# A change to a kernel

A Trainium2 kernel in raw Bass. Each change is traced through the code before it is run; then its result is given, and at the end why.

## The inputs

From the reference program:

~~~python
kernel_name = 'mk_macaron_d1_jaxref_r8_b2c473'
_drawn_inputs = setup_inputs
def setup_inputs(seed: int=0):
    np.random.seed(seed)
    _w = jnp.asarray
    def _L0_attn_setup():
        import jax, jax.numpy as jnp
        import numpy as np
        HIDDEN = 512
        HEAD_DIM = 128
        N_Q_HEADS = 32
        N_KV_HEADS = 8
        SLIDING_WINDOW = 128
        ROPE_THETA = 10000.0
        BATCH, SEQ = (1, 256)
        def _rope(t, pos):
            d = t.shape[-1]
            half = d // 2
            inv_freq = ROPE_THETA ** (-jnp.arange(half, dtype=jnp.float32) / half)
            ang = pos[:, None].astype(jnp.float32) * inv_freq[None, :]
            cos = jnp.cos(ang)[None, :, None, :]
            sin = jnp.sin(ang)[None, :, None, :]
            t1, t2 = (t[..., :half], t[..., half:])
            return jnp.concatenate([t1 * cos - t2 * sin, t1 * sin + t2 * cos], axis=-1)
        key = jax.random.key(seed)
        ks = jax.random.split(key, 5)
        w_scale = HIDDEN ** (-0.5)
        return {'x': jax.random.normal(ks[0], (BATCH, SEQ, HIDDEN), jnp.float32), 'wq': jax.random.normal(ks[1], (HIDDEN, N_Q_HEADS * HEAD_DIM), jnp.float32) * w_scale, 'wk': jax.random.normal(ks[2], (HIDDEN, N_KV_HEADS * HEAD_DIM), jnp.float32) * w_scale, 'wv': jax.random.normal(ks[3], (HIDDEN, N_KV_HEADS * HEAD_DIM), jnp.float32) * w_scale, 'wo': jax.random.normal(ks[4], (N_Q_HEADS * HEAD_DIM, HIDDEN), jnp.float32) * w_scale}
    _L0_attn_in = _L0_attn_setup()
    def _L0_ffn_setup():
        import jax, jax.numpy as jnp
        import numpy as np
        B, S, D, O, E, R = (2, 512, 512, 512, 8, 16)
        TOP_K = 2
        SCALING = 32.0 / 16.0
        key = jax.random.key(seed)
        k = jax.random.split(key, 6)
        x = jax.random.normal(k[0], (B, S, D), dtype=jnp.float32)
        W_base = jax.random.normal(k[1], (O, D), dtype=jnp.float32) * 0.02
        b_base = jax.random.normal(k[2], (O,), dtype=jnp.float32) * 0.02
        W_router = jax.random.normal(k[3], (E, D), dtype=jnp.float32) * 0.01
        lora_A = jax.random.normal(k[4], (E, R, D), dtype=jnp.float32) * (1.0 / np.sqrt(D))
        lora_B = jax.random.normal(k[5], (E, O, R), dtype=jnp.float32) * 0.02
        return {'x': x, 'W_base': W_base, 'b_base': b_base, 'W_router': W_router, 'lora_A': lora_A, 'lora_B': lora_B}
    _L0_ffn_in = _L0_ffn_setup()
    _d = {'L0_attn_x': _L0_attn_in['x'], 'L0_attn_wq': _L0_attn_in['wq'], 'L0_attn_wk': _L0_attn_in['wk'], 'L0_attn_wv': _L0_attn_in['wv'], 'L0_attn_wo': _L0_attn_in['wo'], 'L0_ffn_W_base': _L0_ffn_in['W_base'], 'L0_ffn_b_base': _L0_ffn_in['b_base'], 'L0_ffn_W_router': _L0_ffn_in['W_router'], 'L0_ffn_lora_A': _L0_ffn_in['lora_A'], 'L0_ffn_lora_B': _L0_ffn_in['lora_B']}
    _x0 = _d['L0_attn_x']
    _d['L0_attn_x'] = jax.random.normal(jax.random.fold_in(jax.random.key(seed), 1), (4, 256, 512), dtype=_x0.dtype)
    del _x0
    return _d
def setup_inputs(seed=0):
    import zlib
    import numpy as np
    out = dict(_drawn_inputs(seed))
    spreads = {}
    factors = {}
    for name, (base, spread) in spreads.items():
        noise = np.random.default_rng([zlib.crc32(name.encode()), seed]).standard_normal(out[name].shape)
        drawn = base * np.exp(spread * noise) if base else spread * noise
        out[name] = jnp.asarray(drawn.astype(out[name].dtype))
    for name, factor in factors.items():
        out[name] = (out[name] * factor).astype(out[name].dtype)
    return out
~~~

## The kernel

This version passes the check below. Parts that the changes do not touch are left out, as marked.

~~~python
from contextlib import ExitStack
import numpy as np
import concourse.bass as bass
import concourse.mybir as mybir
from concourse.alu_op_type import AluOpType as ALU
F32 = mybir.dt.float32
F32R = mybir.dt.float32r
I32 = mybir.dt.int32
ACT = mybir.ActivationFunctionType
P = 128
BATCH, SEQ, HID = 4, 256, 512
TOK = BATCH * SEQ
NT = TOK // P
KT = HID // P
HEADS, KV, DH = 32, 8, 128
G = HEADS // KV
WINDOW = 128
EXPERTS, RANK, OUT = 8, 16, 512
ER = EXPERTS * RANK
ARW = ER + EXPERTS
# ... lines 21 to 29 left out
RING = 5
# ... lines 31 to 34 left out
PASSES = ((0, 0), (0, 1), (1, 0))
assert WINDOW == P and SEQ == 2 * P and OUT == HID and G * DH == HID
def constants():
    ident = np.eye(P, dtype=np.float32)
# ... lines 39 to 50 left out
def macaron(nc, x_in, wq, wk, wv, wo, w_base, b_base, w_router, lora_a, lora_b, ident_in, mask_in, rope_in, out):
    ctx = ExitStack()
    with ctx:
        def sb(name, shape, dt=F32):
            return ctx.enter_context(nc.sbuf_tensor(name, shape, dt))
        def sem(name):
            return ctx.enter_context(nc.semaphore(name))
        x = sb("x", [P, NT, HID])
        xnT = [sb(f"xnT_{s}", [P, KT, TOK], F32R) for s in ("hi", "lo")]
        ident = sb("ident", [P, P])
        mask = sb("mask", [P, 3 * P])
        rope = sb("rope", [P, 4, SEQ])
        half_bias = sb("half_bias", [P, OUT])
        ar = [sb(f"ar_{s}", [P, KT, ARW], F32R) for s in ("hi", "lo")]
        lb = [sb(f"lb_{s}", [P, OUT], F32R) for s in ("hi", "lo")]
        raw = sb("raw", [P, RING, HID])
        wq_s = [sb(f"wq_{s}", [P, KT, G * DH], F32R) for s in ("hi", "lo")]
        wk_s = [sb(f"wk_{s}", [P, KT, DH], F32R) for s in ("hi", "lo")]
        wv_s = [sb(f"wv_{s}", [P, KT, DH], F32R) for s in ("hi", "lo")]
        wo_s = [sb(f"wo_{s}", [P, G, HID], F32R) for s in ("hi", "lo")]
        q = [sb(f"q_{s}", [P, 2, G, HALF], F32R) for s in ("hi", "lo")]
        k_both = sb("k_hi_lo", [P, 2, 2, HALF], F32R)
        k = [k_both[:, s, :, :] for s in range(2)]
        v = [sb(f"v_{s}", [P, 2, HT, DH], F32R) for s in ("hi", "lo")]
        swap = sb("swap", [P, 2, HID])
        rot = sb("rot", [P, 2, HID])
        sm = sb("sm", [P, 2, 3 * P])
        prob = sb("prob", [P, 2, 3 * P])
        pT = [sb(f"pT_{s}", [P, 3, G, P], F32R) for s in ("hi", "lo")]
        oT = [sb(f"oT_{s}", [P, 2, 2, G, P], F32R) for s in ("hi", "lo")]
# ... lines 81 to 85 left out
        stats = sb("stats", [P, NT, 6])
        mv = sb("mv", [P, NT, 2])
        var = sb("var", [P, NT])
        rstd = sb("rstd", [P, NT])
# ... lines 90 to 92 left out
        esub = sb("esub", [P, 2, 8])
        ebuf = sb("ebuf", [P, 2, 2, 16])
# ... lines 95 to 100 left out
        ones_b = prob[:, :, :].rearrange("p a c -> p (a c)")
        b_stage, ones = ones_b[0:1, 0:OUT], ones_b[0:1, OUT:OUT + P]
        wb = [q[s][:, 0, :, :] for s in range(2)]
# ... lines 104 to 110 stand in the diff
        la_landed, lbr_landed, b_landed = sem("lora_a_landed"), sem("lora_b_landed"), sem("bias_landed")
# ... lines 112 to 118 stand in the diff
        ht_done, hthi_done, htlo_done = sem("hT_done"), sem("hT_hi"), sem("hT_lo")
        out_done, x_out = sem("ffn_out_done"), sem("ffn_x_done")
        stored = sem("stored")
        raw_landed = [sem(f"raw_landed{i}") for i in range(RING)]
        conv_hi, conv_lo, wo_lo = sem("w_hi_done"), sem("w_lo_done"), sem("wo_lo_done")
        a_done, a_free = sem("proj_done"), sem("proj_bank_read")
        vcopy_done, vt_done = sem("vT_copied"), sem("v_transposed")
        swap_done, t2_done, sum_done = sem("swap_done"), sem("sin_done"), sem("rope_sum_done")
        qhi_done, qlo_done, vhi_done = sem("qk_hi"), sem("qk_lo"), sem("v_hi")
        part_done = sem("part_scores_done")
        s_done, min_done, exp_done = sem("scores_done"), sem("min_done"), sem("exp_done")
        rinv_done, norm_done = sem("rinv_done"), sem("norm_done")
        t_done, pthi_done, ptlo_done = sem("pT_done"), sem("pT_hi"), sem("pT_lo")
        pv_done, othi_done, otlo_done = sem("pv_done"), sem("oT_hi"), sem("oT_lo")
        c_done, x_added = sem("wo_done"), sem("attn_x_done")
# ... lines 134 to 157 left out
        def _(sp):
            sp.dma_start(ident[:, :], ident_in).then_inc(ident_landed, 16)
# ... lines 160 to 165 stand in the diff
                sp.dma_start(raw[:, slot, :] if len(src.shape) == 2 else
                             raw[:, slot, :].rearrange("p (t n) -> p t n", t=KT), src).then_inc(raw_landed[slot], 16)
# ... lines 168 to 171 left out
            def group(g, last):
# ... lines 173 to 175 left out
                for kind, i in order:
# ... lines 177 to 182 left out
                    elif kind == "q":
                        if i < WO_POOL:
                            sp.wait_ge(conv_lo, wo_lo_pool(g, i))
                        else:
                            sp.wait_ge(wo_lo, wo_lo_dve(g, i))
                        off, src = 5 + i, wq_src(g + 1, i)
                    else:
# ... lines 190 to 202 stand in the diff
            with sp.Fori(1, KV - 1) as g:
                group(g, False)
            group(KV - 1, True)
            sp.wait_ge(kept, 32)
            sp.wait_ge(s_done, SLOTS * (2 * KV - 1))
# ... lines 208 to 210 left out
            for t in range(NT):
                sp.wait_ge(x_out, NT + t + 1)
                sp.dma_start(ov[:, t, :], x[:, t, :]).then_inc(stored, 16)
            sp.wait_ge(stored, 16 * NT)
        @block.gpsimd
        def _(pool):
# ... lines 217 to 229 stand in the diff
                if len(hi.shape) == 3:
                    src = src.rearrange("p (t n) -> p t n", t=KT)
                nc.gpsimd.tensor_tensor(lo, src, hi.bitcast(F32), ALU.subtract).then_inc(conv_lo, 1)
# ... lines 233 to 238 left out
            def rope_sum(j, m):
                r = 5 * j + m
                pool.wait_ge(t2_done, r + 1)
                pool.wait_ge(a_free, 6 * j + m + 1)
                nc.gpsimd.tensor_tensor(rot[:, m % 2, :], rot[:, m % 2, :], swap[:, m % 2, :],
                                        ALU.add).then_inc(sum_done, 1)
            def rope_lo(j, m, par):
                r = 5 * j + m
                hi = k[0][:, par, :] if m == 0 else q[0][:, par, m - 1, :]
                lo = k[1][:, par, :] if m == 0 else q[1][:, par, m - 1, :]
                pool.wait_ge(qhi_done, r + 1)
                nc.gpsimd.tensor_tensor(lo, rot[:, m % 2, :], hi.bitcast(F32), ALU.subtract).then_inc(qlo_done, 1)
            def weights(g, hf, s, last):
# ... lines 252 to 256 left out
                if hf == 0 and s == 7 and not last:
                    for i in range(KT):
                        split_lo(wq_pos(g + 1, i), (6 + 5 + i) % RING, wq_s[0][:, i, :], wq_s[1][:, i, :])
                if hf == 1 and s == 2 and not last:
                    split_lo(wv_pos(g + 1), (6 + 9) % RING, wv_s[0][:, :, :], wv_s[1][:, :, :])
            def group(g, last):
# ... lines 263 to 337 stand in the diff
                if len(dst.shape) == 3:
                    src = src.rearrange("p (t n) -> p t n", t=KT)
                nc.scalar.activation(dst, src, ACT.Copy).then_inc(conv_hi, 1)
# ... lines 341 to 365 left out
            def rope_hi(j, m, par):
                r = 5 * j + m
                hi = k[0][:, par, :] if m == 0 else q[0][:, par, m - 1, :]
                act.wait_ge(sum_done, r + 1)
                wait(act, s_done, SLOTS * (j - 1))
                nc.scalar.activation(hi, rot[:, m % 2, :], ACT.Copy).then_inc(qhi_done, 1)
# ... lines 372 to 380 left out
            def softmax_exp(u, s):
                act.wait_ge(min_done, u + 1)
                wait(act, t_done, u - 1)
                for i, (lo, hi) in enumerate(((0, P), (P, 3 * P))):
                    last = nc.scalar.activation(prob[:, s % 2, lo:hi], sm[:, s % 2, lo:hi], ACT.Exp,
                                                bias=nmax[:, s % 2, i:i + 1], scale=-1.0,
# ... lines 387 to 393 left out
            def o_hi(beta, par):
                for i in range(2):
                    act.wait_ge(pv_done, 2 * beta + i + 1)
                    wait(act, c_done, 2 * (beta - 1))
                    nc.scalar.activation(oT[0][:, par, i, :, :], O[i][:, :].rearrange("p (h n) -> p h n", h=G),
                                         ACT.Copy).then_inc(othi_done, 1)
            def group(g, first, last):
                for hf in range(2):
                    for s in range(SLOTS):
                        u, beta, b = 16 * g + 8 * hf + s, 4 * g + 2 * hf + s // G, s // G
                        start = first and hf == 0
# ... lines 405 to 414 stand in the diff
                            rope_swap(2 * g + hf + 1, m)
                        if s % G == 1 and not (start and b == 0):
# ... lines 417 to 436 stand in the diff
                group(g, False, False)
# ... lines 438 to 444 stand in the diff
            def then(ins):
# ... lines 446 to 460 stand in the diff
                then(nc.vector.tensor_scalar(y.bitcast(I32), a.bitcast(I32), -1.0, RSQRT_MAGIC, ALU.mult, ALU.add))
                for _ in range(NEWTON):
# ... lines 463 to 478 stand in the diff
                arv = S[pr % 2][:, 0:2 * ARW].rearrange("p (i c) -> p i c", i=2)
                lg = arv[:, :, ER:ARW]
                eb = ebuf[:, pr % 2, :, :]
# ... lines 482 to 503 left out
                for i in range(2):
                    last = nc.vector.scalar_tensor_tensor(
                        sm[:, i, 0:ER].rearrange("p (e r) -> p e r", e=EXPERTS),
                        arv[:, i, 0:ER].rearrange("p (e r) -> p e r", e=EXPERTS), 2.0,
                        wgt[:, i, :].unsqueeze(2).broadcast_to([P, EXPERTS, RANK]), ALU.mult, ALU.mult)
                last.then_inc(hw_done, 1)
# ... lines 510 to 557 stand in the diff
            def rope_cos(j, m):
                r = 5 * j + m
                dve.wait_ge(swap_done, r + 1)
                wait(dve, qlo_done, {0: r, 1: r - 2}.get(m, r - 1))
                nc.vector.tensor_tensor(rot[:, m % 2, :].rearrange("p (b s) -> p b s", b=2),
# ... lines 563 to 568 stand in the diff
                                        v[0][:, par, :, :].bitcast(F32), ALU.subtract).then_inc(a_free, 1)
            def softmax_min(u, s):
# ... lines 571 to 573 left out
                nc.vector.tensor_tensor(part[:, :], sc[:, P:2 * P], mask[:, 0:P], ALU.add).then_inc(part_done, 1)
# ... lines 575 to 592 left out
            def o_lo(beta, par):
                for i in range(2):
                    dve.wait_ge(othi_done, 2 * beta + i + 1)
                    nc.vector.tensor_tensor(oT[1][:, par, i, :, :], O[i][:, :].rearrange("p (h n) -> p h n", h=G),
                                            oT[0][:, par, i, :, :].bitcast(F32), ALU.subtract).then_inc(otlo_done, 1)
            def x_add(beta, b, i):
# ... lines 599 to 604 stand in the diff
                    nc.vector.tensor_tensor(wo_s[1][:, i, :], raw[:, (6 + i) % RING, :], wo_s[0][:, i, :].bitcast(F32),
                                            ALU.subtract).then_inc(wo_lo, 1)
            def group(g, first, last):
                for hf in range(2):
                    for s in range(SLOTS):
# ... lines 610 to 623 left out
                            o_lo(beta - 1, (b + 1) % 2)
                        if not (start and s == 0):
# ... lines 626 to 672 stand in the diff
                last.then_inc(prep_tr, 1)
                pe.wait_ge(b_landed, 16)
                pe.wait_ge(preset, 1)
                mm(bank[7][:, :], ones, b_stage, start=True, stop=True).then_inc(prep_tr, 1)
            def x_transpose(ln, t):
                i = NT * ln + t
# ... lines 679 to 685 stand in the diff
                pe.wait_ge(xlo_done, NT * 2 * f + 2 * pr + 2)
                wait(pe, hw_done, p - 1)
                for i in range(2):
                    c = slice((2 * pr + i) * P, (2 * pr + i + 1) * P)
                    for n, (a, b) in enumerate(PASSES):
                        for d in range(KT):
# ... lines 692 to 740 stand in the diff
                    if i == 0:
                        wait(pe, a_free, 6 * j + m - 1)
                    if hf == 0 and i == 0 and m in (0, 1, 5):
                        pe.wait_ge(conv_hi, {0: wk_pos(g), 1: wq_pos(g, KT - 1), 5: wv_pos(g)}[m] + 1)
                    if hf == 0 and i == 2 * KT and m in (0, 1, 5):
                        pe.wait_ge(conv_lo, {0: wk_lo(g), 1: wq_lo(g, KT - 1), 5: wv_lo(g)}[m])
                    a, b = PASSES[i // KT]
                    d = i % KT
                    w = wk_s[a][:, d, :] if m == 0 else wv_s[a][:, d, :] if m == 5 else wq_s[a][:, d, (m - 1) * DH:m * DH]
                    last = mm(A[m % 2][:, :], w, xnT[b][:, d, hf * HALF:(hf + 1) * HALF],
                              start=(i == 0), stop=(i == 11))
                    if i == 11:
                        last.then_inc(a_done, 1)
# ... lines 754 to 802 left out
            def group(g, first, last):
                for hf in range(2):
                    j = 2 * g + hf
                    for s in range(SLOTS):
                        u, beta, b = 16 * g + 8 * hf + s, 4 * g + 2 * hf + s // G, 2 * hf + s // G
                        start = first and b == 0
                        scores(u, s, j, hf)
                        if s == 0:
# ... lines 811 to 816 stand in the diff
                        if not (start and s == 0):
                            p_transpose(u - 1, s - 1)
# ... lines 819 to 840 stand in the diff
    import concourse.bacc as bacc
    from concourse.bass_utils import run_bass_kernel_spmd
# ... lines 843 to 854 left out
~~~

## The check

Each version is built for the chip and then run in the instruction-level simulator with its race detector on. The run must end, and the outputs must be finite and agree with the reference within bounds. A version can fail by a data race, a semaphore race, a deadlock, NaN or inf, wrong values, a read of memory that it has not written, or a refusal by the build. The simulator fills memory that was never written with NaN and refuses most reads of bytes that still belong to an earlier tile.

## Change 1, to the kernel above

~~~diff
--- before.py
+++ after.py
@@ -104,7 +104,18 @@
         wb_keep = [nc.dram_tensor(f"wb_keep_{s}", [P, KT, OUT], F32, kind="Internal").ap() for s in ("hi", "lo")]
         bank = [ctx.enter_context(nc.psum_tensor(f"bank{i}", [P, 512], F32)) for i in range(8)]
         A, S, T, O, C = bank[0:2], bank[2:4], bank[4], bank[5:7], bank[7]
-        OUTB = [[bank[4], bank[5]], [bank[6], bank[7]]]
+        OUTB = [[[bank[4], bank[5]], [bank[6], bank[7]]], [[bank[0], bank[1]], [bank[6], bank[7]]]]
+        HTB = [bank[0], bank[4]]
+        def xt_bank(ln, t):
+            if ln == 1 and t >= NT // 2:
+                return S[t % 2]
+            if ln == 2 and t >= 2:
+                return bank[4 + t % 2]
+            return A[t % 2]
+        def xn_buf(ln, t):
+            if ln == 1:
+                return (prob, sm)[t % 2][:, :, P:3 * P]
+            return swap[:, t % 2, :].rearrange("p (a n) -> p a n", a=2)
         ident_landed, tables_landed = sem("ident_landed"), sem("tables_landed")
         x_landed = [sem(f"x_landed{i}") for i in range(NT // 2)]
         w_landed = [sem(f"ffn_w_landed{i}") for i in range(4)]
@@ -112,7 +123,7 @@
         preset = sem("preset")
         prep_tr, prep_hi, prep_lo = sem("prep_transposed"), sem("prep_hi"), sem("prep_lo")
         kept, refetched = sem("wb_kept"), sem("wb_refetched")
-        step = sem("dve_step")
+        step, aggr = sem("dve_step"), sem("mean_var_done")
         xn_done, tr_done, xhi_done, xlo_done = sem("xn_done"), sem("xT_done"), sem("xT_hi"), sem("xT_lo")
         biased = sem("bias_added")
         ar_done, esub_done, e_done, hw_done = sem("ar_done"), sem("esub_done"), sem("e_done"), sem("hw_done")
@@ -160,6 +171,9 @@
             xv = x_in.rearrange("b (s p) d -> p (b s) d", p=P)
             for i in range(NT // 2):
                 sp.dma_start(x[:, 2 * i:2 * i + 2, :], xv[:, 2 * i:2 * i + 2, :]).then_inc(x_landed[i], 16)
+                if i == 0:
+                    sp.dma_start(raw[:, 4, :], lora_a.rearrange("e r d -> (e r) d")).then_inc(la_landed, 16)
+                    sp.dma_start(rot[0:EXPERTS, 1, :], w_router).then_inc(la_landed, 16)
             sp.dma_start(mask[:, :], mask_in).then_inc(tables_landed, 16)
             sp.dma_start(rope[:, :, :], rope_in).then_inc(tables_landed, 16)
             def piece(slot, src):
@@ -190,13 +204,13 @@
                         sp.wait_ge(conv_lo, wk_lo(g + 1))
                         off, src = 9, wk_src(wv, g + 1)
                     piece((6 + off) % RING, src)
-            sp.wait_ge(prep_tr, 5)
+            sp.wait_ge(prep_tr, 6)
             piece(0, wk_src(wk, 0))
             for i in range(KT):
                 piece((1 + i) % RING, wq_src(0, i))
             sp.wait_ge(conv_lo, wk_lo(0))
             piece(5 % RING, wk_src(wv, 0))
-            sp.wait_ge(prep_lo, 4)
+            sp.wait_ge(prep_lo, 6)
             for s in range(2):
                 sp.dma_start(wb_keep[s], wb[s].bitcast(F32)).then_inc(kept, 16)
             group(0, False)
@@ -217,13 +231,11 @@
             nc.gpsimd.memset(ones, 1.0).then_inc(preset, 1)
             nc.gpsimd.memset(ebuf[:, :, :, :], -1.0).then_inc(preset, 1)
             nc.gpsimd.memset(two[:, :, :], -1.0).then_inc(preset, 1)
-            def bias(f):
-                ln = 2 * f
-                if f == 0:
+            def bias(f, t):
+                if f == 0 and t == 0:
                     pool.wait_ge(prep_hi, 8)
-                for t in range(NT):
-                    pool.wait_ge(xn_done, NT * ln + t + 1)
-                    nc.gpsimd.tensor_tensor(x[:, t, :], x[:, t, :], half_bias[:, :], ALU.add).then_inc(biased, 1)
+                pool.wait_ge(xn_done, NT * 2 * f + t + 1)
+                nc.gpsimd.tensor_tensor(x[:, t, :], x[:, t, :], half_bias[:, :], ALU.add).then_inc(biased, 1)
             def split_lo(n, slot, hi, lo):
                 pool.wait_ge(conv_hi, n + 1)
                 src = raw[:, slot, :]
@@ -263,75 +275,72 @@
                 for hf in range(2):
                     for s in range(SLOTS):
                         split, m = (ENDS.get(c) if not (last and hf == 1) else None for c in (s - 1, s))
-                        if split is not None and split < 5:
-                            rope_lo(2 * g + hf + 1, split, 1 - hf)
                         if m is not None and m < 5:
                             rope_sin(2 * g + hf + 1, m)
                             rope_sum(2 * g + hf + 1, m)
+                        if split is not None and split < 5:
+                            rope_lo(2 * g + hf + 1, split, 1 - hf)
                         weights(g, hf, s, last)
-            bias(0)
+            for t in range(NT // 2):
+                bias(0, t)
             split_lo(0, 0, wk_s[0][:, :, :], wk_s[1][:, :, :])
             for i in range(KT):
                 split_lo(1 + i, (1 + i) % RING, wq_s[0][:, i, :], wq_s[1][:, i, :])
+            for t in range(NT // 2, NT):
+                bias(0, t)
             split_lo(5, 0, wv_s[0][:, :, :], wv_s[1][:, :, :])
             for m in range(6):
                 if m < 5:
                     rope_sin(0, m)
-                    rope_sum(0, m)
                 if m:
                     rope_lo(0, m - 1, 0)
             group(0, False)
             with pool.Fori(1, KV - 1) as g:
                 group(g, False)
             group(KV - 1, True)
-            bias(1)
+            for t in range(NT):
+                bias(1, t)
         @block.scalar
         def _(act):
             wbv = w_base.rearrange("(c p) d -> p c d", p=P)
             for c in range(OUT // P):
                 act.dma_start(raw[:, c, :], wbv[:, c, :]).then_inc(w_landed[c], 16)
-            act.dma_start(raw[:, 4, :], lora_a.rearrange("e r d -> (e r) d")).then_inc(la_landed, 16)
-            act.dma_start(rot[0:EXPERTS, 1, :], w_router).then_inc(la_landed, 16)
             lbv = rot[:, 0, :].rearrange("p (c e r) -> p c e r", c=OUT // P, e=EXPERTS)
             for c in range(OUT // P):
                 act.dma_start(lbv[:, c, :, :], lora_b[:, c * P:(c + 1) * P, :].rearrange("e p r -> p e r")).then_inc(lbr_landed, 16)
             act.dma_start(b_stage, b_base.rearrange("(a n) -> a n", a=1)).then_inc(b_landed, 16)
-            for d in range(KT):
-                act.wait_ge(prep_tr, d + 1)
-                nc.scalar.activation(wb[0][:, d, :], bank[d][:, :], ACT.Copy).then_inc(prep_hi, 1)
-            act.wait_ge(prep_tr, 5)
-            nc.scalar.activation(ar[0][:, :, 0:ER], bank[4][:, :].rearrange("p (t n) -> p t n", t=KT),
-                                 ACT.Copy).then_inc(prep_hi, 1)
-            act.wait_ge(prep_tr, 6)
-            nc.scalar.activation(ar[0][:, :, ER:ARW], bank[5][:, 0:KT * EXPERTS].rearrange("p (t n) -> p t n", t=KT),
-                                 ACT.Copy).then_inc(prep_hi, 1)
-            act.wait_ge(prep_tr, 7)
-            nc.scalar.activation(lb[0][:, :], bank[6][:, :], ACT.Copy).then_inc(prep_hi, 1)
-            act.wait_ge(prep_tr, 8)
-            nc.scalar.activation(half_bias[:, :], bank[7][:, :], ACT.Copy, scale=0.5).then_inc(prep_hi, 1)
+            def prepare():
+                act.wait_ge(prep_tr, 1)
+                nc.scalar.activation(ar[0][:, :, 0:ER], bank[2][:, :].rearrange("p (t n) -> p t n", t=KT),
+                                     ACT.Copy).then_inc(prep_hi, 1)
+                act.wait_ge(prep_tr, 2)
+                nc.scalar.activation(ar[0][:, :, ER:ARW], bank[3][:, 0:KT * EXPERTS].rearrange("p (t n) -> p t n", t=KT),
+                                     ACT.Copy).then_inc(prep_hi, 1)
+                for d in range(KT):
+                    act.wait_ge(prep_tr, 3 + d)
+                    nc.scalar.activation(wb[0][:, d, :], bank[4 + d][:, :], ACT.Copy).then_inc(prep_hi, 1)
+            def prepare_lora_b():
+                act.wait_ge(prep_tr, 7)
+                nc.scalar.activation(lb[0][:, :], bank[6][:, :], ACT.Copy).then_inc(prep_hi, 1)
+                act.wait_ge(prep_tr, 8)
+                nc.scalar.activation(half_bias[:, :], bank[7][:, :], ACT.Copy, scale=0.5).then_inc(prep_hi, 1)
             def x_hi(ln, t):
                 i = NT * ln + t
                 act.wait_ge(tr_done, i + 1)
-                nc.scalar.activation(xnT[0][:, :, t * P:(t + 1) * P], A[i % 2][:, :].rearrange("p (c n) -> p c n", c=KT),
-                                     ACT.Copy).then_inc(xhi_done, 1)
+                nc.scalar.activation(xnT[0][:, :, t * P:(t + 1) * P],
+                                     xt_bank(ln, t)[:, :].rearrange("p (c n) -> p c n", c=KT), ACT.Copy).then_inc(xhi_done, 1)
             def ht_hi(f, pr):
                 p = 4 * f + pr
                 act.wait_ge(ht_done, p + 1)
                 wait(act, out_done, NT * f + 2 * (pr - 1))
-                nc.scalar.activation(oT[0][:, pr % 2, 0, 0:2, :], A[0][:, 0:2 * P].rearrange("p (i n) -> p i n", i=2),
+                nc.scalar.activation(oT[0][:, pr % 2, 0, 0:2, :], HTB[f][:, 0:2 * P].rearrange("p (i n) -> p i n", i=2),
                                      ACT.Copy).then_inc(hthi_done, 1)
-            def ffn(f):
-                for pr in range(NT // 2):
-                    p = 4 * f + pr
-                    x_hi(2 * f, 2 * pr)
-                    x_hi(2 * f, 2 * pr + 1)
-                    if pr:
-                        ht_hi(f, pr - 1)
-                    act.wait_ge(esub_done, p + 1)
-                    if p == 0:
-                        act.wait_ge(preset, 3)
-                    nc.scalar.activation(ebuf[:, pr % 2, :, 0:EXPERTS], esub[:, :, :], ACT.Exp).then_inc(e_done, 1)
-                ht_hi(f, NT // 2 - 1)
+            def router_exp(f, pr):
+                p = 4 * f + pr
+                act.wait_ge(esub_done, p + 1)
+                if p == 0:
+                    act.wait_ge(preset, 3)
+                nc.scalar.activation(ebuf[:, pr % 2, :, 0:EXPERTS], esub[:, :, :], ACT.Exp).then_inc(e_done, 1)
             def split_hi(n, slot, count, dst):
                 act.wait_ge(raw_landed[slot], 16 * count)
                 src = raw[:, slot, :]
@@ -405,10 +414,11 @@
                         if s == 0:
                             v_hi(2 * g + hf, hf)
                         softmax_exp(u, s)
+                        if last and hf == 1 and s == 3:
+                            x_hi(2, 0)
+                            x_hi(2, 1)
                         weights(g, hf, s, last, (0, 1))
                         split, m = (ENDS.get(c) if not (last and hf == 1) else None for c in (s - 1, s))
-                        if split is not None and split < 5:
-                            rope_hi(2 * g + hf + 1, split, 1 - hf)
                         if m == 5:
                             v_copy(2 * g + hf + 1)
                         elif m is not None:
@@ -417,20 +427,36 @@
                             o_hi(beta - 1, (b + 1) % 2)
                         if not (start and s == 0):
                             p_hi(u - 1, s - 1, beta - (s % G == 0))
+                        if split is not None and split < 5:
+                            rope_hi(2 * g + hf + 1, split, 1 - hf)
                         weights(g, hf, s, last, (2, 3))
-            ffn(0)
-            for t in range(NT):
+            prepare()
+            for pr in range(NT // 2):
+                x_hi(0, 2 * pr)
+                x_hi(0, 2 * pr + 1)
+                if pr == 1:
+                    prepare_lora_b()
+                if pr:
+                    ht_hi(0, pr - 1)
+                router_exp(0, pr)
+                if pr == 1:
+                    split_hi(0, 0, 1, wk_s[0][:, :, :])
+                    for i in range(KT):
+                        split_hi(1 + i, (1 + i) % RING, 1, wq_s[0][:, i, :])
+                if pr == 2:
+                    split_hi(5, 0, 2, wv_s[0][:, :, :])
+            for t in range(NT // 2):
                 x_hi(1, t)
-            split_hi(0, 0, 1, wk_s[0][:, :, :])
-            for i in range(KT):
-                split_hi(1 + i, (1 + i) % RING, 1, wq_s[0][:, i, :])
-            split_hi(5, 0, 2, wv_s[0][:, :, :])
+            ht_hi(0, NT // 2 - 1)
             act.wait_ge(kept, 32)
             for m in range(6):
                 if m < 5:
                     rope_swap(0, m)
                 if m:
                     rope_hi(0, m - 1, 0)
+                if m in (0, 2):
+                    x_hi(1, 4 + m)
+                    x_hi(1, 5 + m)
             v_copy(0)
             group(0, True, False)
             with act.Fori(1, KV - 1) as g:
@@ -438,7 +464,16 @@
             group(KV - 1, False, True)
             p_hi(16 * KV - 1, SLOTS - 1, 4 * KV - 1)
             o_hi(4 * KV - 1, 1)
-            ffn(1)
+            router_exp(1, 0)
+            x_hi(2, 2)
+            x_hi(2, 3)
+            for pr in range(1, NT // 2):
+                if pr > 1:
+                    x_hi(2, 2 * pr)
+                    x_hi(2, 2 * pr + 1)
+                ht_hi(1, pr - 1)
+                router_exp(1, pr)
+            ht_hi(1, NT // 2 - 1)
         @block.vector
         def _(dve):
             steps = [0]
@@ -446,15 +481,17 @@
                 steps[0] += 1
                 ins.then_inc(step, 1)
                 dve.wait_ge(step, steps[0])
-            def norm_stats(ln, h):
-                t0, t1 = 4 * h, 4 * h + 4
-                for t in range(t0, t1):
-                    if ln == 0 and t % 2 == 0:
-                        dve.wait_ge(x_landed[t // 2], 16)
-                    then(nc.vector.bn_stats(stats[:, t, :], x[:, t, :]))
-                for t in range(t0, t1):
-                    last = nc.vector.bn_aggr(mv[:, t, :], stats[:, t, :])
-                then(last)
+            def norm_stats(ln, t):
+                if ln == 0 and t % 2 == 0:
+                    dve.wait_ge(x_landed[t // 2], 16)
+                elif ln == 1:
+                    dve.wait_ge(x_out, t + 1)
+                elif ln == 2:
+                    dve.wait_ge(x_added, 8 * (KV - 1) + t + 1)
+                then(nc.vector.bn_stats(stats[:, t, :], x[:, t, :]))
+                nc.vector.bn_aggr(mv[:, t, :], stats[:, t, :]).then_inc(aggr, 1)
+            def norm_rstd(ln, t0, t1):
+                dve.wait_ge(aggr, NT * ln + t1)
                 vr, y, a, b = var[:, t0:t1], rstd[:, t0:t1], nt1[:, t0:t1], nt2[:, t0:t1]
                 then(nc.vector.tensor_scalar(vr, mv[:, t0:t1, 1], EPS, None, ALU.add))
                 then(nc.vector.tensor_scalar(a.bitcast(I32), vr.bitcast(I32), 1, None, ALU.logical_shift_right))
@@ -463,16 +500,20 @@
                     then(nc.vector.tensor_tensor(a, y, y, ALU.mult))
                     then(nc.vector.scalar_tensor_tensor(b, a, -0.5, vr, ALU.mult, ALU.mult))
                     then(nc.vector.scalar_tensor_tensor(y, b, 1.5, y, ALU.add, ALU.mult))
+            def norm(ln, t0, t1):
+                for t in range(t0, t1):
+                    norm_stats(ln, t)
+                norm_rstd(ln, t0, t1)
             def xn(ln, t):
                 i = NT * ln + t
                 wait(dve, tr_done, i - 1)
-                nc.vector.tensor_scalar(swap[:, i % 2, :], x[:, t, :], mv[:, t, 0:1], rstd[:, t:t + 1],
+                nc.vector.tensor_scalar(xn_buf(ln, t), x[:, t, :].rearrange("p (a n) -> p a n", a=2), mv[:, t, 0:1], rstd[:, t:t + 1],
                                         ALU.subtract, ALU.mult).then_inc(xn_done, 1)
             def x_lo(ln, t):
                 i = NT * ln + t
                 dve.wait_ge(xhi_done, i + 1)
                 c = slice(t * P, (t + 1) * P)
-                nc.vector.tensor_tensor(xnT[1][:, :, c], A[i % 2][:, :].rearrange("p (c n) -> p c n", c=KT),
+                nc.vector.tensor_tensor(xnT[1][:, :, c], xt_bank(ln, t)[:, :].rearrange("p (c n) -> p c n", c=KT),
                                         xnT[0][:, :, c].bitcast(F32), ALU.subtract).then_inc(xlo_done, 1)
             def router(f, pr):
                 p = 4 * f + pr
@@ -510,48 +551,28 @@
             def ht_lo(f, pr):
                 p = 4 * f + pr
                 dve.wait_ge(hthi_done, p + 1)
-                nc.vector.tensor_tensor(oT[1][:, pr % 2, 0, 0:2, :], A[0][:, 0:2 * P].rearrange("p (i n) -> p i n", i=2),
+                nc.vector.tensor_tensor(oT[1][:, pr % 2, 0, 0:2, :], HTB[f][:, 0:2 * P].rearrange("p (i n) -> p i n", i=2),
                                         oT[0][:, pr % 2, 0, 0:2, :].bitcast(F32), ALU.subtract).then_inc(htlo_done, 1)
             def ffn_out(f, pr):
                 for i in range(2):
                     t = 2 * pr + i
                     dve.wait_ge(out_done, NT * f + t + 1)
                     dve.wait_ge(biased, NT * f + t + 1)
-                    nc.vector.scalar_tensor_tensor(x[:, t, :], OUTB[pr % 2][i][:, :], 0.5, x[:, t, :],
+                    nc.vector.scalar_tensor_tensor(x[:, t, :], OUTB[f][pr % 2][i][:, :], 0.5, x[:, t, :],
                                                    ALU.mult, ALU.add).then_inc(x_out, 1)
-            def ffn(f):
-                ln = 2 * f
-                norm_stats(ln, 0)
-                xn(ln, 0)
-                xn(ln, 1)
-                if f == 0:
-                    prepare()
-                for pr in range(NT // 2):
-                    x_lo(ln, 2 * pr)
-                    x_lo(ln, 2 * pr + 1)
-                    if pr == 0:
-                        norm_stats(ln, 1)
-                    if pr < NT // 2 - 1:
-                        xn(ln, 2 * pr + 2)
-                        xn(ln, 2 * pr + 3)
-                    if pr:
-                        ht_lo(f, pr - 1)
-                    router(f, pr)
-                    if pr:
-                        ffn_out(f, pr - 1)
-                ht_lo(f, NT // 2 - 1)
-                ffn_out(f, NT // 2 - 1)
-            def prepare():
+            def prepare_router():
+                dve.wait_ge(prep_hi, 1)
+                nc.vector.tensor_tensor(ar[1][:, :, 0:ER], bank[2][:, :].rearrange("p (t n) -> p t n", t=KT),
+                                        ar[0][:, :, 0:ER].bitcast(F32), ALU.subtract).then_inc(prep_lo, 1)
+                dve.wait_ge(prep_hi, 2)
+                nc.vector.tensor_tensor(ar[1][:, :, ER:ARW], bank[3][:, 0:KT * EXPERTS].rearrange("p (t n) -> p t n", t=KT),
+                                        ar[0][:, :, ER:ARW].bitcast(F32), ALU.subtract).then_inc(prep_lo, 1)
+            def prepare_dense():
                 for d in range(KT):
-                    dve.wait_ge(prep_hi, d + 1)
-                    nc.vector.tensor_tensor(wb[1][:, d, :], bank[d][:, :], wb[0][:, d, :].bitcast(F32),
+                    dve.wait_ge(prep_hi, 3 + d)
+                    nc.vector.tensor_tensor(wb[1][:, d, :], bank[4 + d][:, :], wb[0][:, d, :].bitcast(F32),
                                             ALU.subtract).then_inc(prep_lo, 1)
-                dve.wait_ge(prep_hi, 5)
-                nc.vector.tensor_tensor(ar[1][:, :, 0:ER], bank[4][:, :].rearrange("p (t n) -> p t n", t=KT),
-                                        ar[0][:, :, 0:ER].bitcast(F32), ALU.subtract).then_inc(prep_lo, 1)
-                dve.wait_ge(prep_hi, 6)
-                nc.vector.tensor_tensor(ar[1][:, :, ER:ARW], bank[5][:, 0:KT * EXPERTS].rearrange("p (t n) -> p t n", t=KT),
-                                        ar[0][:, :, ER:ARW].bitcast(F32), ALU.subtract).then_inc(prep_lo, 1)
+            def prepare_lora_b():
                 dve.wait_ge(prep_hi, 7)
                 nc.vector.tensor_tensor(lb[1][:, :], bank[6][:, :], lb[0][:, :].bitcast(F32),
                                         ALU.subtract).then_inc(prep_lo, 1)
@@ -563,6 +584,12 @@
                                         A[m % 2][:, :].rearrange("p (b s) -> p b s", b=2),
                                         rope[:, 0 if m == 0 else 2, :].unsqueeze(1).broadcast_to([P, 2, SEQ]),
                                         ALU.mult).then_inc(a_free, 1)
+            def rope_sum(j, m):
+                r = 5 * j + m
+                dve.wait_ge(t2_done, r + 1)
+                dve.wait_ge(a_free, 6 * j + m + 1)
+                nc.vector.tensor_tensor(rot[:, m % 2, :], rot[:, m % 2, :], swap[:, m % 2, :],
+                                        ALU.add).then_inc(sum_done, 1)
             def v_lo(j, par):
                 dve.wait_ge(vhi_done, j + 1)
                 nc.vector.tensor_tensor(v[1][:, par, :, :], A[1][:, :].rearrange("p (t n) -> p t n", t=HT),
@@ -599,6 +626,21 @@
                 dve.wait_ge(c_done, 2 * beta + i + 1)
                 wait(dve, x_added, 2 * beta + i)
                 nc.vector.tensor_tensor(x[:, 2 * b + i, :], C[:, :], x[:, 2 * b + i, :], ALU.add).then_inc(x_added, 1)
+            def ffn_start(s):
+                if s in (0, 4):
+                    norm_stats(2, s // 2)
+                    norm_stats(2, s // 2 + 1)
+                if s in (1, 5):
+                    norm_rstd(2, s // 2, s // 2 + 2)
+                if s == 2:
+                    dve.wait_ge(sum_done, 5 * 2 * KV)
+                    dve.wait_ge(vt_done, 2 * KV)
+                if s in (2, 6):
+                    xn(2, s // 2 - 1)
+                    xn(2, s // 2)
+                if s == 3:
+                    x_lo(2, 0)
+                    x_lo(2, 1)
             def wo_split(g):
                 for i in range(WO_POOL, G):
                     dve.wait_ge(conv_hi, wo_pos(g, i) + 1)
@@ -626,47 +668,105 @@
                             p_lo(u - 1, s - 1)
                         if hf == 0 and s == 5:
                             wo_split(g)
-            ffn(0)
-            norm_stats(1, 0)
-            norm_stats(1, 1)
-            xn(1, 0)
-            xn(1, 1)
-            for t in range(NT):
-                x_lo(1, t)
-                if t + 2 < NT:
-                    xn(1, t + 2)
+                        if last and hf == 1:
+                            ffn_start(s)
+            norm(0, 0, 2)
+            xn(0, 0)
+            xn(0, 1)
+            prepare_router()
+            x_lo(0, 0)
+            x_lo(0, 1)
+            prepare_dense()
+            norm(0, 2, NT)
+            xn(0, 2)
+            xn(0, 3)
+            router(0, 0)
+            for pr in range(1, NT // 2):
+                x_lo(0, 2 * pr)
+                x_lo(0, 2 * pr + 1)
+                if pr == 1:
+                    prepare_lora_b()
+                following = (0, 2 * pr + 2) if pr < NT // 2 - 1 else (1, 0)
+                xn(following[0], following[1])
+                xn(following[0], following[1] + 1)
+                ht_lo(0, pr - 1)
+                router(0, pr)
+                if pr == NT // 2 - 1:
+                    x_lo(1, 0)
+                    x_lo(1, 1)
+                    xn(1, 2)
+                    xn(1, 3)
+                ffn_out(0, pr - 1)
+                norm_stats(1, 2 * pr - 2)
+                norm_stats(1, 2 * pr - 1)
+                if pr == 2:
+                    norm_rstd(1, 0, 4)
+            x_lo(1, 2)
+            x_lo(1, 3)
+            ht_lo(0, NT // 2 - 1)
+            ffn_out(0, NT // 2 - 1)
+            norm_stats(1, NT - 2)
+            norm_stats(1, NT - 1)
+            norm_rstd(1, 4, NT)
+            xn(1, 4)
+            xn(1, 5)
             dve.wait_ge(tables_landed, 32)
-            for m in range(5):
-                rope_cos(0, m)
+            for m in range(6):
+                if m < 5:
+                    rope_cos(0, m)
+                if m in (0, 2):
+                    x_lo(1, 4 + m)
+                    x_lo(1, 5 + m)
+                if m == 0:
+                    xn(1, 6)
+                    xn(1, 7)
+                if m:
+                    rope_sum(0, m - 1)
             group(0, True, False)
             with dve.Fori(1, KV - 1) as g:
                 group(g, False, False)
             group(KV - 1, False, True)
+            x_add(4 * KV - 2, BATCH - 2, 1)
             p_lo(16 * KV - 1, SLOTS - 1)
             o_lo(4 * KV - 1, 1)
-            x_add(4 * KV - 2, BATCH - 2, 1)
+            router(1, 0)
             x_add(4 * KV - 1, BATCH - 1, 0)
+            x_lo(2, 2)
+            x_lo(2, 3)
             x_add(4 * KV - 1, BATCH - 1, 1)
-            ffn(1)
+            norm(2, 4, NT)
+            for pr in range(1, NT // 2):
+                if pr > 1:
+                    x_lo(2, 2 * pr)
+                    x_lo(2, 2 * pr + 1)
+                if pr < NT // 2 - 1:
+                    xn(2, 2 * pr + 2)
+                    xn(2, 2 * pr + 3)
+                ht_lo(1, pr - 1)
+                router(1, pr)
+                ffn_out(1, pr - 1)
+            ht_lo(1, NT // 2 - 1)
+            ffn_out(1, NT // 2 - 1)
         @block.tensor
         def _(pe):
             mm, tp = nc.tensor.matmul, nc.tensor.transpose
             def prepare():
                 pe.wait_ge(ident_landed, 16)
+                pe.wait_ge(la_landed, 32)
+                for d in range(KT):
+                    last = tp(bank[2][:, d * P:(d + 1) * P], raw[:, 4, d * P:(d + 1) * P], ident[:, :])
+                last.then_inc(prep_tr, 1)
+                for d in range(KT):
+                    last = tp(bank[3][:, d * EXPERTS:(d + 1) * EXPERTS], rot[0:EXPERTS, 1, d * P:(d + 1) * P],
+                              ident[0:EXPERTS, 0:EXPERTS])
+                last.then_inc(prep_tr, 1)
                 for c in range(OUT // P):
                     pe.wait_ge(w_landed[c], 16)
-                for d in range(KT):
-                    for c in range(OUT // P):
-                        last = tp(bank[d][:, c * P:(c + 1) * P], raw[:, c, d * P:(d + 1) * P], ident[:, :])
-                    last.then_inc(prep_tr, 1)
-                pe.wait_ge(la_landed, 32)
-                for d in range(KT):
-                    last = tp(bank[4][:, d * P:(d + 1) * P], raw[:, 4, d * P:(d + 1) * P], ident[:, :])
-                last.then_inc(prep_tr, 1)
-                for d in range(KT):
-                    last = tp(bank[5][:, d * EXPERTS:(d + 1) * EXPERTS], rot[0:EXPERTS, 1, d * P:(d + 1) * P],
-                              ident[0:EXPERTS, 0:EXPERTS])
-                last.then_inc(prep_tr, 1)
+                    for d in range(KT):
+                        last = tp(bank[4 + d][:, c * P:(c + 1) * P], raw[:, c, d * P:(d + 1) * P], ident[:, :])
+                        if c == OUT // P - 1:
+                            last.then_inc(prep_tr, 1)
+            def prepare_lora_b():
                 pe.wait_ge(lbr_landed, 16 * (OUT // P))
                 for c in range(OUT // P):
                     last = tp(bank[6][:, c * P:(c + 1) * P], rot[:, 0, c * P:(c + 1) * P], ident[:, :])
@@ -679,7 +779,7 @@
                 pe.wait_ge(xn_done, i + 1)
                 wait(pe, xlo_done, i - 1)
                 for c in range(KT):
-                    last = tp(A[i % 2][:, c * P:(c + 1) * P], swap[:, i % 2, c * P:(c + 1) * P], ident[:, :])
+                    last = tp(xt_bank(ln, t)[:, c * P:(c + 1) * P], xn_buf(ln, t)[:, c // 2, c % 2 * P:(c % 2 + 1) * P], ident[:, :])
                 last.then_inc(tr_done, 1)
             def lora_router(f, pr):
                 p = 4 * f + pr
@@ -692,49 +792,28 @@
                             last = mm(S[pr % 2][:, i * ARW:(i + 1) * ARW], xnT[a][:, d, c], ar[b][:, d, :],
                                       start=(n == 0 and d == 0), stop=(n == 2 and d == KT - 1))
                 last.then_inc(ar_done, 1)
-            def dense(f, pr):
-                if pr >= 2:
-                    pe.wait_ge(x_out, NT * f + 2 * pr - 2)
-                for i in range(2):
-                    c = slice((2 * pr + i) * P, (2 * pr + i + 1) * P)
-                    for n, (a, b) in enumerate(PASSES):
-                        for d in range(KT):
-                            mm(OUTB[pr % 2][i][:, :], xnT[a][:, d, c], wb[b][:, d, :],
-                               start=(n == 0 and d == 0), stop=False)
+            def dense(f, pr, lo=0, hi=24):
+                for step_ in range(lo, hi):
+                    i, n, d = step_ // 12, step_ % 12 // KT, step_ % KT
+                    if step_ == 0 and pr >= 2:
+                        pe.wait_ge(x_out, NT * f + 2 * pr - 2)
+                    a, b = PASSES[n]
+                    mm(OUTB[f][pr % 2][i][:, :], xnT[a][:, d, (2 * pr + i) * P:(2 * pr + i + 1) * P], wb[b][:, d, :],
+                       start=(n == 0 and d == 0), stop=False)
             def h_transpose(f, pr):
                 p = 4 * f + pr
                 pe.wait_ge(hw_done, p + 1)
-                pe.wait_ge(xlo_done, NT * 2 * f + min(NT, 2 * pr + 4))
+                pe.wait_ge(xlo_done, NT * 2 * f + (2 * pr + 3 if pr < NT // 2 - 1 else NT if f else NT + 3))
                 for i in range(2):
-                    last = tp(A[0][:, i * P:(i + 1) * P], sm[:, i, 0:ER], ident[:, :])
+                    last = tp(HTB[f][:, i * P:(i + 1) * P], sm[:, i, 0:ER], ident[:, :])
                 last.then_inc(ht_done, 1)
             def lora_out(f, pr):
                 pe.wait_ge(htlo_done, 4 * f + pr + 1)
                 for i in range(2):
                     for n, (a, b) in enumerate(PASSES):
-                        last = mm(OUTB[pr % 2][i][:, :], oT[a][:, pr % 2, 0, i, :], lb[b][:, :],
+                        last = mm(OUTB[f][pr % 2][i][:, :], oT[a][:, pr % 2, 0, i, :], lb[b][:, :],
                                   start=False, stop=(n == 2))
                     last.then_inc(out_done, 1)
-            def ffn(f):
-                if f == 0:
-                    pe.wait_ge(prep_lo, 7)
-                    pe.wait_ge(prep_hi, 8)
-                x_transpose(2 * f, 0)
-                x_transpose(2 * f, 1)
-                if f == 1:
-                    pe.wait_ge(refetched, 32)
-                for pr in range(NT // 2):
-                    lora_router(f, pr)
-                    if pr:
-                        lora_out(f, pr - 1)
-                    if pr < NT // 2 - 1:
-                        if pr:
-                            pe.wait_ge(htlo_done, 4 * f + pr)
-                        x_transpose(2 * f, 2 * pr + 2)
-                        x_transpose(2 * f, 2 * pr + 3)
-                    dense(f, pr)
-                    h_transpose(f, pr)
-                lora_out(f, NT // 2 - 1)
             def project(j, hf, lo, hi, g):
                 for n in range(lo, hi):
                     m, i = n // 12, n % 12
@@ -811,6 +890,14 @@
                             v_transpose(j)
                         if not (last and hf == 1):
                             project(j + 1, 1 - hf, FIRST[s], FIRST[s + 1], g + hf)
+                        elif s == 3:
+                            x_transpose(2, 0)
+                            x_transpose(2, 1)
+                        elif s >= 4:
+                            if s == 4:
+                                pe.wait_ge(refetched, 32)
+                                pe.wait_ge(xlo_done, 2 * NT + 2)
+                            dense(1, 0, 6 * (s - 4), 6 * (s - 3))
                         prev_hf = ((b - 1) % BATCH) // 2
                         if s % G == 1 and not start:
                             values(beta - 1, prev_hf, (b - 1) % 2, j - (s < G))
@@ -819,22 +906,65 @@
                         if s % G >= 2 and not start:
                             out_project(beta - 1, (b - 1) % 2, s % G - 2, g if b else g - 1)
             prepare()
-            ffn(0)
-            for t in range(NT):
-                if t == 0:
-                    pe.wait_ge(htlo_done, 4)
-                x_transpose(1, t)
+            x_transpose(0, 0)
+            x_transpose(0, 1)
+            pe.wait_ge(prep_lo, 2)
+            lora_router(0, 0)
+            x_transpose(0, 2)
+            x_transpose(0, 3)
+            pe.wait_ge(prep_lo, 6)
+            dense(0, 0)
+            prepare_lora_b()
+            h_transpose(0, 0)
+            for pr in range(1, NT // 2):
+                lora_router(0, pr)
+                if pr == 1:
+                    pe.wait_ge(prep_lo, 7)
+                    pe.wait_ge(prep_hi, 8)
+                lora_out(0, pr - 1)
+                following = (0, 2 * pr + 2) if pr < NT // 2 - 1 else (1, 0)
+                x_transpose(following[0], following[1])
+                x_transpose(following[0], following[1] + 1)
+                dense(0, pr)
+                if pr == NT // 2 - 1:
+                    x_transpose(1, 2)
+                    x_transpose(1, 3)
+                h_transpose(0, pr)
+            lora_out(0, NT // 2 - 1)
+            pe.wait_ge(xlo_done, NT + NT // 2)
+            for m in range(6):
+                project(0, 0, 12 * m, 12 * (m + 1), 0)
+                if m in (0, 2):
+                    x_transpose(1, 4 + m)
+                    x_transpose(1, 5 + m)
             pe.wait_ge(xlo_done, 2 * NT)
-            project(0, 0, 0, 6 * 12, 0)
             group(0, True, False)
             with pe.Fori(1, KV - 1) as g:
                 group(g, False, False)
             group(KV - 1, False, True)
+            pe.wait_ge(min_done, 16 * KV - 1)
+            lora_router(1, 0)
             p_transpose(16 * KV - 1, SLOTS - 1)
             values(4 * KV - 1, 1, 1, 2 * KV - 1)
             out_project(4 * KV - 1, 1, 0, KV - 1)
+            pe.wait_ge(ptlo_done, 16 * KV)
+            x_transpose(2, 2)
+            x_transpose(2, 3)
             out_project(4 * KV - 1, 1, 1, KV - 1)
-            ffn(1)
+            h_transpose(1, 0)
+            for pr in range(1, NT // 2):
+                if pr == 1:
+                    pe.wait_ge(min_done, 16 * KV)
+                lora_router(1, pr)
+                lora_out(1, pr - 1)
+                if pr < NT // 2 - 1:
+                    x_transpose(2, 2 * pr + 2)
+                    x_transpose(2, 2 * pr + 3)
+                if pr == 1:
+                    pe.wait_ge(x_added, 8 * KV)
+                dense(1, pr)
+                h_transpose(1, pr)
+            lora_out(1, NT // 2 - 1)
 _INS = ["L0_attn_x", "L0_attn_wq", "L0_attn_wk", "L0_attn_wv", "L0_attn_wo", "L0_ffn_W_base", "L0_ffn_b_base",
         "L0_ffn_W_router", "L0_ffn_lora_A", "L0_ffn_lora_B"]
 def kernel(**inputs):
~~~

### Trace

1. The hunks in order.
 - OUTB gains a second set (banks 0,1 / 6,7). HTB is bank0 for f=0 and bank4 for f=1. `xt_bank` and `xn_buf` are new, placing xn in `swap`, `prob` or `sm`. `aggr` is a new semaphore.
 - SP: the lora_a and router loads move here. Thresholds become `prep_tr` 6 and `prep_lo` 6.
 - Pool: bias runs per tile, interleaved with `split_lo`. The prologue loses `rope_sum`, and in the groups `rope_lo` moves after sin/sum.
 - ACT: prepare is reordered (ar in banks 2,3; wb in banks 4..7). FFN 0, layer-1 `x_hi` and the weight splits are interleaved. `x_hi(1,4..7)` moves into the rope loop, and the tail is interleaved.
 - DVE: statistics run per tile. `rope_sum` is new here for j=0, `x_lo(1,4..7)` enters the rope loop, and `ffn_start` enters the last group.
 - PE: matching order, with `dense` sliced into steps and `x_transpose(1,4..7)` placed between projections.

2. Prepare counts. PE increments `prep_tr` 1 (bank2), 2 (bank3), then 3..6 (banks 4..7 at c=3), 7 and 8. ACT waits 1, 2, `3 + d`, 7, 8, and DVE waits `prep_hi` 1, 2, `3 + d`, 7. These agree. SP refills raw slots 0..4 after `prep_tr` 6, when all five raw tiles have been transposed. wb_keep waits `prep_lo` 6, which includes the four wb low parts.

3. Is a prepare bank overwritten early? `lora_router(0, 0)` writes bank2 after `prep_lo` 2. `dense(0, 0)` writes banks 4,5 after `prep_lo` 6, and `prepare_lora_b` writes 6,7 under the same wait. `dense(0, 1)` needs 6,7 back, and PE has waited `prep_lo` 7 and `prep_hi` 8 by then. All close.

4. Bank0 is shared by `xt_bank` and HTB[0].
 - `h_transpose(0, 0)` waits `xlo_done` 3, so tile 2 has left bank0. `h_transpose(0, 3)` waits 11, so tile 2 of layer 1 (i=10) has left.
 - In the other direction, `x_transpose(0, 4)` follows `lora_out(0, 0)`, whose `htlo_done` 1 wait releases hT. `x_transpose(1, 2)` follows `lora_out(0, 2)` in the same way.

5. Does ln=1 read valid statistics? At pr=1 stats(1,0..1) follow ffn_out(0,0). At pr=2 stats(1,2..3) follow, then `norm_rstd(1, 0, 4)` waits `aggr` 12, which is 8 plus 4. `xn(1, 0)` comes at pr=3. In order.

6. Is `prob` free for `xn_buf(1, 0)`? It overlaps `b_stage` and `ones`, last read by the bias matmul. `xn(1, 0)` waits `tr_done` 7, whose transpose PE issues after that matmul, and the Trainium skill's TensorE page has matmuls complete in program order. `sm` columns 128..383 are disjoint from the router's 0..127.

7. Pool bias against splits. `ffn_out(0, 2)` needs `biased` 5, behind `split_lo(0..4)`, which needs `conv_hi` 5. ACT issues those at pr=1, with raw loaded after `prep_tr` 6. ACT's `prep_hi` 8 also comes at pr=1 before the splits, so bias(0,0) can proceed. No cycle.

8. Rope prologue, first trip. Entering it, `xhi_done` and `xlo_done` are 12 (8 for layer 0, 4 for layer 1).
 - PE projects m=0, then transposes tiles 4,5 (xn(1,4), xn(1,5) are already issued). `tr_done` reaches 14.
 - ACT m=0: `rope_swap(0, 0)`, then `x_hi(1, 4)` and `x_hi(1, 5)`. `xhi_done` is 14.
 - DVE m=0: `rope_cos(0, 0)`, x_lo of 4,5, then xn of 6,7 (`tr_done` 13 and 14 are met).

9. Trip m=1.
 - DVE: `rope_cos(0, 1)`, then `rope_sum(0, 0)`, so `sum_done` is 1.
 - ACT: `rope_swap(0, 1)`, then `rope_hi(0, 0)` waits `sum_done` 1, which is met. Pool's `rope_lo(0, 0)` follows, so `qlo_done` is 1.

10. Trip m=2. Which comes first on each queue?
 - DVE: `rope_cos(0, 2)` waits `qlo_done` 1 and passes. Next `if m in (0, 2):` issues `x_lo(1, 6)`, with i=14, so `dve.wait_ge(xhi_done, i + 1)` asks for 15. Only after `x_lo(1, 7)` does `rope_sum(0, m - 1)` issue sum 1, which would make `sum_done` 2.
 - ACT: `rope_swap(0, 2)`, then `if m: rope_hi(0, m - 1, 0)`, with r=1, so `act.wait_ge(sum_done, r + 1)` asks for 2. Only afterwards does `if m in (0, 2):` issue `x_hi(1, 6)`, which would raise `xhi_done` to 15.
 - DVE holds at `xhi_done` 15 with the value at 14. ACT holds at `sum_done` 2 with the value at 1. Each needed increment sits behind the other engine's wait.

11. Can another engine supply either increment? Pool's prologue has lost `rope_sum(0, m)`, and its remaining one is in `group`, after `rope_lo(0, 1)`, which waits `qhi_done` 2 and so waits on ACT. `xhi_done` is incremented only in `x_hi`. Nothing in the printed code breaks the cycle. In the old version Pool made the sums, so no DVE wait could stand in front of them. The cycle is independent of timing.

12. Remaining places, briefly. `sum_done` now has two incrementing engines. Pool's first group sum waits `a_free` 7, which DVE raises only after all five of its sums, so the values do not mix. In the tail, HTB[1]=bank4 and `xt_bank(2, t>=2)` at banks 4,5 wait `ptlo_done` 16·KV and `xlo_done`. FFN 1 is never reached.

13. Weighing. The early FFN part closes on banks and counts. The m=2 cycle between `x_lo(1, 6)` on Vector and `rope_hi(0, 1)` on Scalar occurs on every schedule, before the first attention group. No earlier race was found in the printed lines. The forecast is a deadlock.

Verdict before the run: it deadlocks (chance of passing: 3 in 100).

### Result

The version deadlocked.

~~~text
DeadlockException: Deadlock detected!
simulate(): machine quiescent with 17 timeline(s) still parked — deadlock:
  core 0 I-1946: parked on SemWait { wait: SyncWait { sync_type: semaphore, id: 123, ant_name: Some("xT_hi"), wait_mode: sem_ge_imm, wait_value: Some(15), wait_reg: None }, receive_overhead_ns: 7 }
  core 0 I-263: parked on SemWait { wait: SyncWait { sync_type: semaphore, id: 151, ant_name: Some("qk_hi"), wait_mode: sem_ge_imm, wait_value: Some(2), wait_reg: None }, receive_overhead_ns: 35 }
  core 0 I-3694: parked on SemWait { wait: SyncWait { sync_type: semaphore, id: 145, ant_name: Some("proj_bank_read"), wait_mode: sem_ge_imm, wait_value: Some(4), wait_reg: None }, receive_overhead_ns: 12 }
[cut]
~~~

## Trying a fix

Step 10 found this fault. Vector's line is I-1946, `xT_hi` at 15, asked by `x_lo(1, 6)`. I-263, `qk_hi` at 2, is Pool's `rope_lo(0, 1)`; `proj_bank_read` at 4 fits PE's m=5 projection. The list is cut before Scalar's line. Sum 1 must precede `x_lo(1, 6)`.

~~~diff
--- before.py
+++ after.py
@@ -715,4 +715,6 @@
                 if m < 5:
                     rope_cos(0, m)
+                if m:
+                    rope_sum(0, m - 1)
                 if m in (0, 2):
                     x_lo(1, 4 + m)
@@ -721,6 +723,4 @@
                     xn(1, 6)
                     xn(1, 7)
-                if m:
-                    rope_sum(0, m - 1)
             group(0, True, False)
             with dve.Fori(1, KV - 1) as g:
~~~

On trip m=2 Vector now issues sum 1 with `t2_done` and `a_free` already at 2, so Scalar passes `rope_hi(0, 1)` and reaches `x_hi(1, 6)`. No count, buffer or bank changes, and trip m=0 keeps its order. The risk lies behind the deadlock: the reordered attention groups rest partly on left-out lines, and the overlapped tail of FFN 1 has never run. Its printed bank and count waits appear to close, so a pass is more likely than not. Chance of passing: 72 in 100.

The patched version passed the check.

The run confirms that the cycle is gone; the patched version was not run on a chip. The patch cures the fault and gives up only `x_lo(1, 6)` and `x_lo(1, 7)` going ahead of sum 1.

"Sum 1 must precede `x_lo(1, 6)`" is too strong: `x_hi(1, 6)` and `x_hi(1, 7)` both ahead of `rope_hi(0, 1)` would also break the cycle. Both are needed, because `x_lo(1, 7)` too stands before sum 1 in the failing order. "Appear to close" fails for bank 5, whose release rests on left-out lines.

## Why change 1 failed

Each engine's queue runs in order, so two queues may not each hold, behind a wait of their own, the increment that the other's wait needs. The Trainium skill's PSUM page calls the ScalarE and VectorE queues strict FIFO. Its page on debugging hangs lists unsatisfiable semaphore waits as a cause, so a chip would hang too; not run.

Before the change, all layer 1 `x_lo` and `x_hi` calls preceded the rope loops.

The trace in hindsight. Step 10 decided it, and the message confirms its 15.

Step 11 is false at "no DVE wait could stand in front of them". The old Pool sum waited for `a_free` 6j + m + 1, raised by `rope_cos` after its `swap_done` and `qlo_done` waits. Moving the sum also mattered: on Pool, sum 1 needs from the Vector queue only `a_free` 2, which is raised before `x_lo(1, 6)`.

Step 12 is true but incomplete where it says banks 4,5 "wait `ptlo_done` 16·KV and `xlo_done`": those waits do not show that bank 5 is free. Bank 5 is `O[0]`, `ptlo_done` does not cover its readers, and `x_transpose(2, 3)` waits for `xlo_done` 18, met since `x_lo(2, 1)`. Any release lies in left-out lines, likely of `out_project`. The patched version keeps that tail and passed, which settles it for the checker only.

To carry over. When a computation moves to another engine's queue and two loops are interleaved there, list both engines' waits and increments for each trip in issue order, and check every trip, not just the first.
